# A change to a kernel

A Trainium2 kernel in raw Bass. Each change is traced through the code before it is run; then its result is given, and at the end why.

## The inputs

The reference program's inputs, by name, type and shape:

~~~text
L0_attn_x: float32 [4, 512, 128]
L0_attn_W_state: float32 [128, 128]
L0_attn_b_state: float32 [128]
L0_attn_W_gate: float32 [128, 128]
L0_attn_b_gate: float32 [128]
L0_ffn_ln1_w: float32 [128]
L0_ffn_ln1_b: float32 [128]
L0_ffn_in_proj_w: float32 [384, 128]
L0_ffn_in_proj_b: float32 [384]
L0_ffn_out_proj_w: float32 [128, 128]
L0_ffn_out_proj_b: float32 [128]
L0_ffn_ln2_w: float32 [128]
L0_ffn_ln2_b: float32 [128]
L0_ffn_router_w: float32 [8, 128]
L0_ffn_w1: float32 [8, 128, 256]
L0_ffn_w2: float32 [8, 256, 128]
L1_attn_w_qkv: float32 [128, 3072]
L1_attn_b_qkv: float32 [3072]
L1_attn_w_out: float32 [1024, 128]
L1_attn_b_out: float32 [128]
L1_ffn_Wp1: float32 [128, 128]
L1_ffn_bp1: float32 [128]
L1_ffn_Wp2: float32 [128, 8]
L1_ffn_bp2: float32 [8]
L1_ffn_W1: float32 [8, 128, 256]
L1_ffn_b1: float32 [8, 256]
L1_ffn_W2: float32 [8, 256, 128]
L1_ffn_b2: float32 [8, 128]
L1_ffn_Wo: float32 [128, 128]
L1_ffn_bo: float32 [128]
~~~

## The kernel

This version passes the check below. Parts that the changes do not touch are left out, as marked.

~~~python
from contextlib import ExitStack
import numpy as np
import concourse.bass as bass
from concourse import mybir
ALU = mybir.AluOpType
ACT = mybir.ActivationFunctionType
F32 = mybir.dt.float32
F32R = mybir.dt.float32r
I32 = mybir.dt.int32
X = mybir.AxisListType.X
P = 128
B, T, D = 4, 512, 128
CH = T // P
BD = B * D
H0, HD0 = 16, 8
E = 8
F = 256
FT = F // P
H1, HD1 = 16, 64
PAIRS = H1 // 2
UNIT = 256
UNITS = B * T // UNIT
TB = P // H1
KB = UNIT // TB
MB = KB // 4
VECTOR_SPREADS = (4, 6)
OB = MB // 2
EPS = 1e-5
NEG = -3.0e38
MASKED = -1.0e30
XNT_STEP = (0, 19, 28, 37)
PX_STEP = (0, 27, 35, 46)
ATT_EXP_STEP = (53, 69, 88, 105)
ATTT_STEP = (98, 120, 143, 168)
H2T_STEP = (134, 151, 174, 194)
ROUTER_EXP_STEP = 204
MOE_STEP = 207
MOE_PERIOD = 9
GATE_TANH_STEP = [MOE_STEP + MOE_PERIOD * c + 1 for c in range(CH)]
MOE_LAG = 20
FREE_US = 0.3
COPY_BANKS = 2
COPIES = ([(kind, c) for c in range(CH) for kind in ("xnT", "px")]
          + [("attT", 0), ("attT", 1), ("h2T", 0), ("attT", 2), ("h2T", 1), ("attT", 3), ("h2T", 2), ("h2T", 3)])
COPY_AT = {use: n for n, use in enumerate(COPIES)}
MISC_BANKS = 4
MISC = ([("bias", 0, 0)] + [("qkv", 0, b) for b in range(B)] + [("qkv", 1, b) for b in range(B)]
# ... lines 48 to 50 left out
MISC_AT = {use: n for n, use in enumerate(MISC)}
def build(nc, ins, out):
    with ExitStack() as ctx:
        def sb(name, *shape, dt=F32):
            return ctx.enter_context(nc.sbuf_tensor(name, list(shape), dt))
        def sem(name):
            return ctx.enter_context(nc.semaphore(name))
        bank = [ctx.enter_context(nc.psum_tensor(f"bank{i}", [P, 512], F32)) for i in range(8)]
        first = ExitStack()
        def first_sb(name, *shape):
            return first.enter_context(nc.sbuf_tensor(name, list(shape), F32))
# ... lines 62 to 94 left out
        def over(tensor, shape, first=0):
            flat = tensor[:]
            while len(flat.shape) > 2:
                free = "abcd"[:len(flat.shape) - 1]
                flat = flat.rearrange(f"p {' '.join(free)} -> p {' '.join(free[:-2])} ({free[-2]} {free[-1]})")
            names = "abcd"[:len(shape)]
            flat = flat[:, first:first + int(np.prod(shape))]
            return flat.rearrange(f"p ({' '.join(names)}) -> p {' '.join(names)}", **dict(zip(names, shape)))
# ... lines 103 to 115 left out
        heads_words = sb("heads_words", P, CH * B * 3 * D + CH * 10 * D)
# ... lines 117 to 208 left out
        xc = sb("xc", P, UNIT)
        posb = sb("posb", P, PAIRS, P)
        vt = over(xn_tok, (2, H1 * HD1))
        vb = over(w2, (KB, HD1))
        sc1 = over(heads_words, (KB, H1), CH * B * 3 * D + UNIT * H1)
        m1 = over(heads_words, (3, KB), CH * B * 3 * D + UNIT * H1 + KB * H1)
        pex = over(w1, (4, 4, P)).rearrange("p r k (t g) -> p r k t g", t=TB)
        ptT = over(heads_words, (2, 4, P))
        onT = over(z_tok, (UNIT, PAIRS))
        v_dram = nc.dram_tensor("v_by_token", (2, P, H1 * HD1), F32, kind="Internal").ap()
        S, TR, O, PR = bank[0:2], bank[2:4], [bank[4], bank[7]], bank[5:7]
        FB = [bank[2], bank[3], bank[4], bank[7]]
        YB = [bank[0], bank[1], bank[7], bank[4]]
        QB = [bank[5], bank[2], bank[4], bank[5]]
        KB4 = [bank[6], bank[3], bank[7], bank[6]]
        VB = [bank[0], bank[1], bank[6], bank[5]]
        w_split = sem("w_qkv_split")
        halves_ready = sem("unit_split")
        empty_unit = sem("empty_unit_ready")
        masks_in = sem("masks_loaded")
        xc_ready = sem("unit_staged")
        posb_ready = sem("positions_ready")
        q_ready = sem("q_projected")
        q_free = sem("q_copied")
        k_ready = sem("k_projected")
# ... lines 234 to 241 left out
        sc_max = sem("block_scores_ready")
        sc_sub = sem("unit_scores_centred")
        sc_exp = sem("unit_exp_ready")
        prob = sem("unit_probs_ready")
        small = sem("softmax_step")
        small_split = sem("split_step")
        spread_v = sem("vector_spread_probs")
        spread_p = sem("gpsimd_spread_probs")
        turned = sem("probs_turned")
# ... lines 251 to 258 left out
        def tile_of(t, n):
            return t[:].rearrange("p c b d -> p (c b) d")[:, bass.ds(n, 1), :].rearrange("p a d -> p (a d)")
        def wait_spread(engine, u, m):
            if m in VECTOR_SPREADS:
                engine.wait_ge(spread_v, len(VECTOR_SPREADS) * u + VECTOR_SPREADS.index(m) + 1)
            else:
                others = [n for n in range(MB) if n not in VECTOR_SPREADS]
                engine.wait_ge(spread_p, len(others) * u + others.index(m) + 1)
        def copy_of(n, half, h):
            src = O[n % 2][half * HD1:(half + 1) * HD1, :].rearrange("p (k t q h) -> p k t q h", k=4, t=TB, h=2)
            dst = onT[h * HD1:(h + 1) * HD1, n * 64:(n + 1) * 64, :].rearrange("p (k j t) q -> p k j (t q)", k=4, j=2)
            return dst[:, :, half, :], src[:, :, :, :, h].rearrange("p k t q -> p k (t q)")
        block = ctx.enter_context(nc.Block())
        def misc_bank(use):
            return bank[3 + MISC_AT[use] % MISC_BANKS]
        def turn_bank(c):
            return bank[7] if c < CH - 1 else bank[1]
        def copy_bank(use):
            return bank[1 + COPY_AT[use] % COPY_BANKS]
        @block.sync
        def _(sp):
# ... lines 280 to 297 left out
            for dst, name in ((qT, "mask_q"), (kT, "mask_k")):
                sp.dma_start(dst[HD1:P].rearrange("p (k t) h -> p k (t h)", t=TB),
                             ins[name].unsqueeze(1).broadcast_to(wide)).then_inc(masks_in, 16)
            sp.wait_ge(empty_unit, 1)
            sp.wait_ge(xn2T_done, 1)
            sp.dma_start(xc[:], xn2T[:, 0, :]).then_inc(xc_ready, 16)
            def v_store():
                sp.dma_start(v_dram.rearrange("b p n -> p b n"), vt[:]).then_inc(v_out, 16)
            def v_load():
                sp.dma_start(vb[:], v_dram.rearrange("b (k t) (g d) -> (t g) (b k) d", t=TB, d=HD1)
                             ).then_inc(v_in, 16)
            def y_store(u):
                sp.dma_start(out[bass.ds(u, 1), :, :, :].rearrange("u b p d -> p (u b) d"),
                             s_all[:].rearrange("p c b d -> p (c b) d")[:, bass.ds(2 * u, 2), :]).then_inc(d_out, 16)
# ... lines 312 to 323 left out
            with sp.Fori(0, UNITS - 1) as u:
# ... lines 325 to 330 left out
                sp.wait_ge(v_out, u * 16 + 32)
                sp.wait_ge(pvd, u * MB + MB + 2)
                sp.sem_inc(vb_free, 1)
                v_load()
                sp.wait_ge(y_done, 2 * u + 2)
                y_store(u)
            sp.wait_ge(v_in, 16 * UNITS)
            sp.wait_ge(xc_ready, 16 * (UNITS + 1))
            sp.wait_ge(y_done, 2 * UNITS)
            y_store(UNITS - 1)
            sp.wait_ge(d_out, 16 * UNITS)
        N_EARLY, N_MOE, N_LATE = 7 * 16, 2 * 16, 12 * 16
        @block.gpsimd
        def _(gp):
            nc.gpsimd.memset(ident[:], 0.0).then_inc(ident_zero, 1)
            nc.gpsimd.memset(exps[:], -0.5).then_inc(consts, 1)
            gp.wait_ge(ident_zero, 1)
            nc.gpsimd.affine_select(out=ident[:], in_=ident[:], compare_op=ALU.not_equal, fill=1.0, base=0,
                                    pattern=[[-1, P]], channel_multiplier=1).then_inc(consts, 1)
            nc.gpsimd.memset(zero_state[:], 0.0).then_inc(consts, 1)
            for e in range(E):
                nc.gpsimd.memset(falling[:, e:e + 1], float(E - e)).then_inc(consts, 1)
            gp.wait_ge(consts, 3)
            steps = [0]
            def own(ins_):
                steps[0] += 1
                ins_.then_inc(pool, 1)
                gp.wait_ge(pool, steps[0])
            def deviation(ln, c):
                gp.wait_ge(var_ready, ln * CH + c + 1)
                nc.gpsimd.tensor_tensor(rstd[:, ln, c, :], var[:, ln, c, :], exps[:], ALU.pow).then_inc(rstd_ready, 1)
            def second_norm(c):
                gp.wait_ge(rstd_ready, c + 1)
                own(nc.gpsimd.tensor_tensor(again[:, c, :], mv[:, 0, c, :, 1], rstd[:, 0, c, :], ALU.mult))
                own(nc.gpsimd.tensor_tensor(again[:, c, :], again[:, c, :], rstd[:, 0, c, :], ALU.mult))
                own(nc.gpsimd.tensor_scalar(again[:, c, :], again[:, c, :], EPS, None, ALU.add))
                nc.gpsimd.tensor_tensor(again[:, c, :], again[:, c, :], exps[:], ALU.pow).then_inc(again_ready, 1)
            deviation(0, 0)
            gp.wait_ge(d_early, N_EARLY)
            nc.gpsimd.tensor_copy(ln1_b[:], cols0[:, 2:3].broadcast_to([P, P])).then_inc(ln1_b_ready, 1)
            nc.gpsimd.memset(sc[:], MASKED).then_inc(consts, 1)
            second_norm(0)
# ... lines 373 to 377 left out
            def qk_products(c):
                gp.wait_ge(misc_free, MISC_AT[("qkv", c, B - 1)] + 1)
                n = 0
                for s in range(B):
                    q = qkv[:, c, s:s + 1, 0:D].broadcast_to([P, s + 1, D])
                    ins_ = nc.gpsimd.tensor_tensor(prod[:, c, n:n + s + 1, :], q, qkv[:, c, 0:s + 1, D:2 * D], ALU.mult)
                    n += s + 1
                ins_.then_inc(qk_prod, 1)
            def pv_products(c):
                gp.wait_ge(prob_ready, c + 1)
                n = 0
                for s in range(B):
                    for u in range(s + 1):
                        prb = sc[:, c, s, u, :].unsqueeze(2).broadcast_to([P, H0, HD0])
                        dst = att[:, c, 0, :] if s == 0 else prod[:, c, n, :]
                        ins_ = nc.gpsimd.tensor_tensor(
                            dst.rearrange("p (h d) -> p h d", h=H0), prb,
                            qkv[:, c, u, 2 * D:3 * D].rearrange("p (h d) -> p h d", h=H0), ALU.mult)
                        n += 1
                ins_.then_inc(pv_prod, 1)
            def plus_bias(c):
                gp.wait_ge(normed, c + 1)
                nc.gpsimd.tensor_tensor(
                    xnb[:, c], xn_tok[:, c], rows0[:, 3 * D:4 * D].unsqueeze(1).broadcast_to([P, B, D]),
                    ALU.add).then_inc(xnb_ready, 1)
            plus_bias(0)
            plus_bias(1)
# ... lines 405 to 417 left out
            deviation(1, 3)
            gp.wait_ge(d_late, N_LATE)
            nc.gpsimd.tensor_scalar(w_out[:], w_out[:], 0.5, None, ALU.mult).then_inc(halved, 1)
            nc.gpsimd.tensor_scalar(rows1[:, 0:D], rows1[:, 0:D], 0.5, None, ALU.mult).then_inc(halved, 1)
            def positions_of(chunk):
                nc.gpsimd.tensor_tensor(posb[:], chunk.broadcast_to([P, PAIRS, P]),
                                        bqk[:, 1, :].unsqueeze(2).broadcast_to([P, PAIRS, P]),
                                        ALU.add).then_inc(posb_ready, 1)
            positions_of(pos[:, 0:1, :])
            nc.gpsimd.memset(xn2T[:, UNITS, :], 0.0).then_inc(empty_unit, 1)
            for c in range(CH):
                deviation(2, c)
                gp.wait_ge(normed, 2 * CH + c + 1)
                if c == 0:
                    gp.wait_ge(bc_done, 1)
                nc.gpsimd.tensor_tensor(
                    xnb2[:, c], xn2_tok[:, c], rows1[:, D:2 * D].unsqueeze(1).broadcast_to([P, B, D]),
                    ALU.add).then_inc(xnb2_ready, 1)
            def spread_pool(u, m):
                gp.wait_ge(turned, u * MB + m + 1)
                nc.gpsimd.tensor_tensor(
                    pex[:, m % 4], sc1[:, 4 * m:4 * m + 4, :].unsqueeze(2).broadcast_to([P, 4, TB, H1]),
                    own_token[:].unsqueeze(1).unsqueeze(3).broadcast_to([P, 4, TB, H1]), ALU.mult).then_inc(spread_p, 1)
            def output(u, b):
                s = tile_of(s_all, 2 * u + b)
                gp.wait_ge(s_free, 2 * u + b + 3)
                nc.gpsimd.tensor_tensor(s, s, tile_of(z1, 2 * u + b), ALU.mult).then_inc(gated, 1)
                gp.wait_ge(gated, 2 * u + b + 1)
                nc.gpsimd.tensor_tensor(s, s, tile_of(x_tok, 2 * u + b), ALU.add).then_inc(y_done, 1)
            gp.wait_ge(k_free, 4)
            positions_of(pos[:, 1:2, :])
            with gp.Fori(0, UNITS - 1) as u:
                gp.wait_ge(prob, u + 1)
                for m in range(4):
                    spread_pool(u, m)
                gp.wait_ge(k_free, 4 * u + 8)
                positions_of(pos[:, bass.ds(u + 2, 1), :])
                spread_pool(u, 5)
                spread_pool(u, 7)
                output(u, 0)
                output(u, 1)
            gp.wait_ge(prob, UNITS)
            for m in range(MB):
                if m not in VECTOR_SPREADS:
                    spread_pool(UNITS - 1, m)
            for b in range(2):
                output(UNITS - 1, b)
        @block.tensor
        def _(pe):
            def fill(use):
                n = MISC_AT[use]
                if n >= MISC_BANKS:
                    pe.wait_ge(misc_free, n - MISC_BANKS + 1)
                return misc_bank(use)
            def turn(dst, src):
                for b in range(B):
                    mm = pe.transpose(dst[:, b * P:(b + 1) * P], src[:, b, :], ident[:])
                return mm
            def fill_copy(use):
                n = COPY_AT[use]
                if n >= COPY_BANKS:
                    pe.wait_ge(copied, n - COPY_BANKS + 1)
                return copy_bank(use)
            def turn_xn(c):
                pe.wait_ge(normed, c + 1)
                turn(fill_copy(("xnT", c)), xn_tok[:, c]).then_inc(copy_ready, 1)
            def proj_px(c):
                dst = fill_copy(("px", c))
                pe.wait_ge(copied, COPY_AT[("xnT", c)] + 1)
                pe.matmul(dst[:], w_state[:], xnT[:, c].rearrange("p b t -> p (b t)"),
                          start=True, stop=True).then_inc(copy_ready, 1)
            def per_token(use, lhs, rhs, n):
                dst = fill(use)
                for b in range(B):
                    mm = pe.matmul(dst[:, b * n:(b + 1) * n], lhs[:, b, :], rhs, start=(b == 0), stop=(b == B - 1),
                                   skip_group_check=True)
                mm.then_inc(misc_ready, 1)
            def heads(c):
                for b in range(B):
                    pe.matmul(fill(("qkv", c, b))[:, 0:3 * D], xnT[:, c, b, :], w_in[:],
                              start=True, stop=True).then_inc(misc_ready, 1)
            def turn_att(c):
                pe.wait_ge(att_ready, c + 1)
                turn(fill_copy(("attT", c)), att[:, c]).then_inc(copy_ready, 1)
            def gate(c):
                per_token(("gate", c, 0), xnT[:, c], w_gate[:], D)
            def proj(c):
                pe.wait_ge(copied, COPY_AT[("attT", c)] + 1)
                per_token(("proj", c, 0), attT[:, c], w_op[:], D)
            def turn_h2(c):
                pe.wait_ge(normed, CH + c + 1)
                turn(fill_copy(("h2T", c)), z_tok[:, c]).then_inc(copy_ready, 1)
            def router(c):
                pe.wait_ge(copied, COPY_AT[("h2T", c)] + 1)
                per_token(("router", c, 0), h2T[:, c], w_router[:], E)
# ... lines 513 to 547 left out
            def hidden(i):
                c, e = divmod(i, E)
                for f in range(FT):
                    n = FT * i + f
                    if n < 4:
                        pe.wait_ge(misc_free, len(MISC))
                        pe.wait_ge(copied, len(COPIES))
                    else:
                        pe.wait_ge(hg_ready, n - 3)
                    pe.matmul(bank[1 + n % 4][:], w1[:, (e * F + f * P):(e * F + (f + 1) * P)],
                              h2T[:, c].rearrange("p b t -> p (b t)"), start=True, stop=True).then_inc(hm_ready, 1)
            def mix_out(i):
                e = i % E
                pe.wait_ge(hg_ready, FT * (i + 1))
                if i >= 2:
                    pe.wait_ge(y_free, i - 1)
                for f in range(FT):
                    for b in range(B):
                        mm = pe.matmul(bank[5 + i % 2][:, b * D:(b + 1) * D],
                                       hg[:, (FT * i + f) % 4, b * P:(b + 1) * P], w2[:, e, f, :],
                                       start=(f == 0 and b == 0), stop=(f == FT - 1), skip_group_check=True)
                mm.then_inc(y_ready, 1)
            def turn_state(c):
                pe.wait_ge(chain_state, (c + 1) * P)
                if c:
                    pe.wait_ge(xn2T_done, c)
                turn(turn_bank(c), state[:, c]).then_inc(sT_ready, 1)
            def turn_xn2(c):
                pe.wait_ge(normed, 2 * CH + c + 1)
                pe.wait_ge(sT_free, c + 1)
                turn(turn_bank(c), xn2_tok[:, c]).then_inc(xn2T_ready, 1)
# ... lines 579 to 589 left out
            def w_parts(part, cols):
                return w_hi[:, part, cols], w_lo[:, part, cols]
            def product(dst, left, right, start, stop):
                pairs = [(left[0], right[0]), (left[0], right[1]), (left[1], right[0])]
                for n, (lhs, rhs) in enumerate(pairs):
                    mm = pe.matmul(dst, lhs, rhs, start=start and n == 0, stop=stop and n == 2, skip_group_check=True)
                return mm
# ... lines 597 to 631 left out
            def scores(u, m, first=False):
                if not first or m >= 2:
                    pe.wait_ge(sc_max, u * MB + m - 1)
                for i in range(4):
                    cols = slice((4 * m + i) * TB, (4 * m + i + 1) * TB)
                    mm = pe.matmul(S[m % 2][:, i * P:(i + 1) * P], qT[:, cols, :].rearrange("p t h -> p (t h)"),
                                   kT[:, cols, :].rearrange("p t h -> p (t h)"),
                                   start=(i == 0), stop=(i == 3), skip_group_check=True)
                mm.then_inc(score, 1)
            def turn_probs(u, m, last=False):
                wait_spread(pe, u, m)
                if m == 0 and not last:
                    pe.wait_ge(q_free, 4 * u + 6)
                if m == 1 and not last:
                    pe.wait_ge(k_free, 4 * u + 6)
                pe.wait_ge(tcopy, u * MB + m + 1)
                for i in range(4):
                    mm = pe.transpose(TR[m % 2][:, i * P:(i + 1) * P],
                                      pex[:, m % 4, i].rearrange("p t g -> p (t g)"), ident[:])
                mm.then_inc(turned, 1)
            def values(u, last=False):
                for m in range(MB):
                    if m and m + 1 < MB:
                        turn_probs(u, m + 1)
                    if m == MB - 1:
                        attention_out(u, 0, last)
                    if m == 0:
                        pe.wait_ge(v_in, u * 16 + 16)
                    pe.wait_ge(tcopy, u * MB + m + 3)
                    if m % 2 == 0:
                        pe.wait_ge(even_copied, u * OB + m // 2 + 1)
                        pe.wait_ge(odd_copied, u * OB + m // 2 + 1)
                    if not last and m == 0:
                        pe.wait_ge(q_free, 4 * u + 7)
                    if not last and m == 2:
                        pe.wait_ge(k_free, 4 * u + 7)
                    for i in range(4):
                        half, col = i % 2, 2 * (m % 2) + i // 2
                        mm = pe.matmul(O[m // 2 % 2][half * HD1:(half + 1) * HD1, col * P:(col + 1) * P],
                                       vb[:, 4 * m + i, :], ptT[:, m % 2, i], start=(col == 0), stop=(col == 3),
                                       skip_group_check=True)
                    mm.then_inc(pvd, 1)
                    if not last and m in (1, 3):
                        project_v(u + 1, 2 + m // 2)
            def attention_out(u, b, last=False):
                pe.wait_ge(even_copied, u * OB + 2 * b + 4)
                pe.wait_ge(odd_copied, u * OB + 2 * b + 4)
                if last:
                    pe.wait_ge(s_free, 2 * u + b + 1)
                else:
                    pe.wait_ge(v_free, 4 * u + 8 - b)
                for p in range(PAIRS):
                    mm = pe.matmul(PR[b][:, 0:D], onT[:, b * P:(b + 1) * P, p], w_out[:, p, :],
                                   start=(p == 0), stop=(p == PAIRS - 1))
                mm.then_inc(s_ready, 1)
# ... lines 687 to 725 left out
            for b in range(B):
# ... lines 727 to 734 left out
                mm.then_inc(r_ready, 1)
            pe.wait_ge(sc_max, MB)
            for b in range(B):
                pe.wait_ge(r_done, b + 1)
# ... lines 739 to 747 left out
            with pe.Fori(0, UNITS - 1) as u:
                project_heads(u + 1, 0, (0, 1))
                project_heads(u + 1, 1, (0, 1))
                project_heads(u + 1, 0, (2, 3))
                project_v(u + 1, 0)
                project_v(u + 1, 1)
                project_heads(u + 1, 1, (2,))
                turn_probs(u, 0)
                project_heads(u + 1, 1, (3,))
                turn_probs(u, 1)
                values(u)
                for m in range(MB):
                    scores(u + 1, m)
                    if m == 1:
                        attention_out(u, 1)
            turn_probs(UNITS - 1, 0, last=True)
            turn_probs(UNITS - 1, 1, last=True)
            values(UNITS - 1, last=True)
            attention_out(UNITS - 1, 1, last=True)
        @block.scalar
        def _(act):
            def halves(t):
                return t.rearrange("p b t -> p (b t)")
            def copy_half(use, h, dst, bias=None, scale=1.0):
                c = use[1]
                if h == 0:
                    act.wait_ge(copy_ready, COPY_AT[use] + 1)
                cols = slice(h * 256, (h + 1) * 256)
                o, i = halves(dst[:, c])[:, cols], copy_bank(use)[:, cols]
                ins_ = (nc.scalar.copy(o, i) if bias is None else
                        nc.scalar.activation(o, i, ACT.Identity, bias=bias, scale=scale))
                if h:
                    ins_.then_inc(copied, 1)
            def side(t):
                for c in range(CH):
                    for h in range(2):
# ... lines 784 to 791 left out
                        if t == GATE_TANH_STEP[c] + 2 * h:
                            act.wait_ge(misc_free, MISC_AT[("gate", c, 0)] + 1)
                            cols = slice(2 * h, 2 * h + 2)
                            o = nc.scalar.activation(tg[:, c, cols], tg[:, c, cols], ACT.Tanh, scale=0.5)
                            if h:
                                o.then_inc(tg_ready, 1)
                        if t == MOE_STEP + MOE_PERIOD * E * (c + 1) + MOE_LAG + 2 * h:
                            act.wait_ge(z_ready, c + 1)
                            cols = slice(2 * h, 2 * h + 2)
                            o = nc.scalar.activation(tz[:, c, cols], x1[:, c, cols], ACT.Tanh, scale=0.5)
                            if h:
                                o.then_inc(tz_ready, 1)
                    if t == ATT_EXP_STEP[c]:
                        act.wait_ge(sc_ready, c + 1)
                        nc.scalar.activation(sc[:, c].rearrange("p a b h -> p (a b h)"),
                                             sc[:, c].rearrange("p a b h -> p (a b h)"), ACT.Exp,
                                             scale=float(HD0) ** -0.5).then_inc(pe_ready, 1)
                if t == ROUTER_EXP_STEP:
                    act.wait_ge(lg_ready, 1)
                    nc.scalar.activation(ex[:], ex[:], ACT.Exp).then_inc(ex_ready, 1)
                i, r = divmod(t - MOE_STEP, MOE_PERIOD)
                if 0 <= i < CH * E and r in (0, 2, 4, 6):
                    n, h = FT * i + r // 4, r // 2 % 2
                    if h == 0:
                        act.wait_ge(hm_ready, n + 1)
                        if n >= 4:
                            act.wait_ge(y_ready, n // 2 - 1)
                    cols = slice(h * 256, (h + 1) * 256)
                    o = nc.scalar.activation(hg[:, n % 4, cols], bank[1 + n % 4][:, cols], ACT.Gelu)
                    if h:
                        o.then_inc(hg_ready, 1)
            act.wait_ge(consts, 3)
            nc.scalar.activation(zero_state[:], zero_state[:], ACT.Tanh)
            act.wait_ge(d_early, N_EARLY)
            for h in range(2):
                copy_half(("xnT", 0), h, xnT)
            for h in range(2):
                copy_half(("px", 0), h, px, cols0[:, 0:1])
            for t in range(T):
                act.wait_ge(chain_sum, t + 1)
                nc.scalar.activation(state[:, t // P, :, t % P], bank[0][:, 0:B], ACT.Tanh).then_inc(chain_state, 1)
                side(t)
            for t in range(T, MOE_STEP + MOE_PERIOD * E * CH + MOE_LAG + 3):
                side(t)
            def q_copy(u, quads):
                for quad in quads:
                    act.wait_ge(q_ready, 4 * u + quad + 1)
                    for j in range(2):
                        for h in range(2):
                            pair = 2 * quad + j
                            rows = slice(h * HD1, (h + 1) * HD1)
                            q = nc.scalar.activation(qT[0:HD1, :, 2 * pair + h], QB[quad][rows, j * UNIT:(j + 1) * UNIT],
                                                     ACT.Identity, bias=bq8[rows, pair:pair + 1],
                                                     scale=float(HD1) ** -0.5)
                    q.then_inc(q_free, 1)
            def even_copy(u, n):
                act.wait_ge(pvd, u * MB + 2 * n + 4)
                if n % 2 == 0:
                    act.wait_ge(s_ready, 2 * u + n // 2 + 1)
                for h in range(2):
                    dst, src = copy_of(n, 0, h)
                    o = nc.scalar.copy(dst, src)
                o.then_inc(even_copied, 1)
            def values(u):
                for m in range(MB):
                    act.wait_ge(turned, u * MB + m + 5)
                    act.wait_ge(pvd, u * MB + m + 1)
                    nc.scalar.copy(ptT[:, m % 2].rearrange("p k c -> p (k c)"), TR[m % 2][:]).then_inc(tcopy, 1)
                    if m >= 2 and m % 2 == 0:
                        even_copy(u, m // 2 - 1)
                even_copy(u, OB - 1)
            act.wait_ge(bc_done, 2)
            q_copy(0, range(4))
            act.wait_ge(p1_ready, 1)
            nc.scalar.activation(a1[:], bank[2][:, 0:B], ACT.Gelu, bias=b_p1[:]).then_inc(a1_ready, 1)
            for b in range(B):
                act.wait_ge(d_exp[b], 16)
                for f in range(FT):
                    n = b * FT + f
                    act.wait_ge(f_ready, n + 1)
                    nc.scalar.activation(hg1[:, b, f, :], FB[n % 4][:], ACT.Gelu,
                                         bias=ew[:, b, 2 * F + f:2 * F + f + 1]).then_inc(f_gelu, 1)
            for b in range(B):
                act.wait_ge(z1_ready, b + 1)
                nc.scalar.activation(tz1[:, :, b], z1[:, :, b], ACT.Tanh, scale=0.5).then_inc(tz1_ready, 1)
            act.sem_inc(tcopy, 2)
            act.sem_inc(even_copied, 2)
            with act.Fori(0, UNITS - 1) as u:
                q_copy(u + 1, (0,))
                act.wait_ge(sc_sub, u + 1)
                nc.scalar.activation(sc1[:], sc1[:], ACT.Exp).then_inc(sc_exp, 1)
                q_copy(u + 1, (1, 2, 3))
                values(u)
            act.wait_ge(sc_sub, UNITS)
            nc.scalar.activation(sc1[:], sc1[:], ACT.Exp).then_inc(sc_exp, 1)
            values(UNITS - 1)
        @block.vector
        def _(dve):
            count = [0]
            def own(ins_):
                count[0] += 1
                ins_.then_inc(vec, 1)
                return count[0]
            def stats_of(ln, c, src, b):
                own(nc.vector.bn_stats(stats[:, ln, c, b, :], src[:, c, b, :]))
            def aggr_of(ln, c, b, done):
                dve.wait_ge(vec, done)
                return own(nc.vector.bn_aggr(mv[:, ln, c, b, :], stats[:, ln, c, b, :]))
            def variance(ln, c, done):
                dve.wait_ge(vec, done)
                nc.vector.tensor_scalar(var[:, ln, c, :], mv[:, ln, c, :, 1], EPS, None, ALU.add).then_inc(var_ready, 1)
            def read(use):
                dve.wait_ge(misc_ready, MISC_AT[use] + 1)
                return misc_bank(use)
            def flat(t):
                return t.rearrange("p b t -> p (b t)")
            def ln_stats(ln, c, src):
                for b in range(B):
                    stats_of(ln, c, src, b)
                    yield 0.2
                base = count[0] - B
                for b in range(B):
                    last = aggr_of(ln, c, b, base + b + 1)
                    if b % 2:
                        yield 0.15
                variance(ln, c, last)
                yield 0.07
            def norm(ln, c, src, dst):
                dve.wait_ge(rstd_ready, ln * CH + c + 1)
                for b in range(B):
                    ins_ = nc.vector.tensor_scalar(dst[:, c, b, :], src[:, c, b, :], mv[:, ln, c, b, 0:1],
                                                   rstd[:, ln, c, b:b + 1], ALU.subtract, ALU.mult)
                    if b == B - 1:
                        ins_.then_inc(normed, 1)
                        if ln == 0 and c:
                            assert slot[0] < XNT_STEP[c], (c, slot)
                    yield 0.2
# ... lines 929 to 935 left out
            def until(t):
                while slot[0] < t:
                    yield None
# ... lines 939 to 969 left out
            def pause(steps):
                yield from until(slot[0] + steps)
            def evac_xn2T(c):
                dve.wait_ge(xn2T_ready, c + 1)
                for h in range(2):
                    ins_ = nc.vector.tensor_copy(xn2T[:, 2 * c + h, :], turn_bank(c)[:, h * UNIT:(h + 1) * UNIT])
                    if h:
                        ins_.then_inc(xn2T_done, 1)
                    yield 0.34
            def heads(c):
                dve.wait_ge(again_ready, c + 1)
                for b in range(B):
                    nc.vector.scalar_tensor_tensor(out=qkv[:, c, b, :], in0=read(("qkv", c, b))[:, 0:3 * D],
                                                   scalar=again[:, c, b:b + 1], in1=rows0[:, 0:3 * D],
                                                   op0=ALU.mult, op1=ALU.add).then_inc(misc_free, 1)
                    yield 0.47
            def att_scores(c):
# ... lines 987 to 1002 left out
            def att_probs(c):
                yield from until(ATT_EXP_STEP[c] + 1)
                dve.wait_ge(pe_ready, c + 1)
                last = own(nc.vector.tensor_reduce(rs0[:, c], sc[:, c].rearrange("p s u h -> p s h u"), X, ALU.add))
                yield 0.34
                dve.wait_ge(vec, last)
                last = own(nc.vector.reciprocal(rs0[:, c], rs0[:, c]))
                yield 0.47
                dve.wait_ge(vec, last)
                nc.vector.tensor_tensor(sc[:, c], sc[:, c], rs0[:, c].unsqueeze(2).broadcast_to([P, B, B, H0]),
                                        ALU.mult).then_inc(prob_ready, 1)
                yield 0.34
            def att_values(c):
                dve.wait_ge(pv_prod, c + 1)
                n = 1
                for s in range(1, B):
                    ins_ = nc.vector.tensor_reduce(att[:, c, s, :], prod[:, c, n:n + s + 1, :].rearrange("p u e -> p e u"),
                                                   X, ALU.add)
                    n += s + 1
                    if s < B - 1:
                        yield 0.2 + 0.13 * s
                ins_.then_inc(att_ready, 1)
                assert slot[0] < ATTT_STEP[c], (c, slot)
                yield 0.6
            def gate_sum(c):
                for h in range(2):
                    i = slice(2 * h, 2 * h + 2)
                    ins_ = nc.vector.tensor_tensor(
                        tg[:, c, i], read(("gate", c, 0))[:, h * 256:(h + 1) * 256].rearrange("p (b d) -> p b d", b=2),
                        rows0[:, 4 * D:5 * D].unsqueeze(1).broadcast_to([P, 2, D]), ALU.add)
                    if h:
                        ins_.then_inc(misc_free, 1)
                        assert slot[0] < GATE_TANH_STEP[c], (c, slot)
                    yield 0.34
            def attention_sum(c):
                dve.wait_ge(xnb_ready, c + 1)
                for h in range(2):
                    i = slice(2 * h, 2 * h + 2)
                    ins_ = nc.vector.tensor_tensor(flat(x1[:, c, i]), read(("proj", c, 0))[:, h * 256:(h + 1) * 256],
                                                   flat(xnb[:, c, i]), ALU.add)
                    if h:
                        ins_.then_inc(misc_free, 1)
                    yield 0.34
                dve.wait_ge(misc_free, MISC_AT[("proj", c, 0)] + 1)
                yield from ln_stats(1, c, x1)
            def second(c):
                yield from norm(1, c, x1, z_tok)
                assert slot[0] < H2T_STEP[c], (c, slot)
            def logits(c):
                ins_ = nc.vector.tensor_copy(lg[:, c * B:(c + 1) * B, :],
                                             read(("router", c, 0))[:, 0:B * E].rearrange("p (b e) -> p b e", b=B))
                ins_.then_inc(misc_free, 1)
                yield 0.1
            def side():
# ... lines 1057 to 1109 left out
                def wide(v):
                    return v.unsqueeze(2).broadcast_to([P, CH * B, E])
# ... lines 1112 to 1114 left out
                dve.wait_ge(vec, m)
                nc.vector.tensor_tensor(ex[:], lg[:], wide(r16[:, 0]), ALU.subtract).then_inc(lg_ready, 1)
                assert slot[0] <= ROUTER_EXP_STEP, slot
                yield 0.2
                def first_max(src, top, n, hot):
                    m = own(nc.vector.tensor_tensor(hot[:], src[:], wide(top), ALU.is_equal))
                    dve.wait_ge(vec, m)
                    m = own(nc.vector.tensor_tensor(hot[:], hot[:], fall, ALU.mult))
                    yield 0.2
                    dve.wait_ge(vec, m)
                    m = own(nc.vector.tensor_reduce(r16[:, n], hot[:], X, ALU.max))
                    dve.wait_ge(vec, m)
                    own(nc.vector.tensor_tensor(hot[:], hot[:], wide(r16[:, n]), ALU.is_equal))
                    yield 0.2
# ... lines 1129 to 1150 left out
                def constants():
                    dve.wait_ge(d_late, N_LATE)
                    nc.vector.tensor_scalar(rows1[:, D:2 * D], rows1[:, D:2 * D], 0.3, None, ALU.mult).then_inc(bc_done, 1)
                    yield 0.2
                    nc.vector.tensor_scalar(bq8[:], bqk[:, 0, :], float(HD1) ** -0.5, None, ALU.mult).then_inc(bc_done, 1)
                    yield 0.2
                spare = constants()
# ... lines 1158 to 1187 left out
            for t in range(T):
# ... lines 1189 to 1195 left out
                if t and t % P == 0:
                    dve.wait_ge(copied, COPY_AT[("px", t // P)] + 1)
                nc.vector.tensor_tensor(bank[0][:, 0:B], px[:, t // P, :, t % P], prev, ALU.add).then_inc(chain_sum, 1)
                slot[0] = t
                budget = min(budget + FREE_US, FREE_US)
# ... lines 1201 to 1208 left out
            def k_copy(u, quad, halves=(0, 1)):
                dve.wait_ge(k_ready, 4 * u + quad + 1)
                if quad == 0:
                    dve.wait_ge(posb_ready, u + 1)
                for h in halves:
                    rows = slice(h * HD1, (h + 1) * HD1)
                    pairs = slice(2 * quad, 2 * quad + 2)
                    for b in range(2):
                        k = nc.vector.tensor_tensor(
                            kT[0:HD1, b * P:(b + 1) * P, 4 * quad + h:4 * quad + h + 3:2].rearrange("p t j -> p j t"),
                            KB4[quad][rows, :].rearrange("p (j b t) -> p j b t", j=2, b=2)[:, :, b, :],
                            posb[rows, pairs, :], ALU.add)
                if halves[-1] == 1:
                    k.then_inc(k_free, 1)
            def v_copy(u, n):
                b, half = divmod(n, 2)
                cols = slice(half * 512, (half + 1) * 512)
                dve.wait_ge(v_ready, 4 * u + n + 1)
                nc.vector.tensor_tensor(vt[:, b, cols], VB[n][:], bv_row[:, cols], ALU.add).then_inc(v_free, 1)
            def per_block(t):
                return t.unsqueeze(2).broadcast_to([P, KB, H1])
            def block_scores(u, m):
                dve.wait_ge(score, u * MB + m + 1)
                nc.vector.tensor_reduce(sc1[:, 4 * m:4 * m + 4, :],
                                        S[m % 2][:].rearrange("p (k t g) -> p k g t", k=4, t=TB), X, ALU.max
                                        ).then_inc(sc_max, 1)
            def centre(u):
                dve.wait_ge(sc_max, u * MB + MB)
                nc.vector.tensor_reduce(m1[:, 0], sc1[:], X, ALU.max).then_inc(small, 1)
                dve.wait_ge(small, u * 3 + 1)
                nc.vector.tensor_tensor(sc1[:], sc1[:], per_block(m1[:, 0]), ALU.subtract).then_inc(sc_sub, 1)
            def probs(u):
                dve.wait_ge(sc_exp, u + 1)
                nc.vector.tensor_reduce(m1[:, 1], sc1[:], X, ALU.add).then_inc(small, 1)
                dve.wait_ge(small, u * 3 + 2)
                nc.vector.reciprocal(m1[:, 2], m1[:, 1]).then_inc(small, 1)
                dve.wait_ge(small, u * 3 + 3)
                nc.vector.tensor_tensor(sc1[:], sc1[:], per_block(m1[:, 2]), ALU.mult).then_inc(prob, 1)
            def spread_vector(u, m):
                if m == VECTOR_SPREADS[0]:
                    dve.wait_ge(prob, u + 1)
                dve.wait_ge(turned, u * MB + m + 1)
                nc.vector.tensor_tensor(
                    pex[:, m % 4], sc1[:, 4 * m:4 * m + 4, :].unsqueeze(2).broadcast_to([P, 4, TB, H1]),
                    own_token[:].unsqueeze(1).unsqueeze(3).broadcast_to([P, 4, TB, H1]), ALU.mult).then_inc(spread_v, 1)
            def odd_copy(u, n):
                dve.wait_ge(pvd, u * MB + 2 * n + 4)
                if n % 2 == 0:
                    dve.wait_ge(s_ready, 2 * u + n // 2 + 1)
                for h in range(2):
                    dst, src = copy_of(n, 1, h)
                    o = nc.vector.tensor_copy(dst, src)
                o.then_inc(odd_copied, 1)
            def output(u, b):
                dve.wait_ge(s_ready, 2 * u + b + 3)
                nc.vector.tensor_tensor(tile_of(s_all, 2 * u + b), PR[b][:, 0:D], rows1[:, 0:D],
                                        ALU.add).then_inc(s_free, 1)
            for _ in evac_xn2T(CH - 2):
                pass
# ... lines 1268 to 1283 left out
            dve.wait_ge(vec, m)
            m = own(nc.vector.tensor_tensor(eq, lgs, rt[:, 2, :, 0:1].broadcast_to([1, B, E]), ALU.is_equal))
            dve.wait_ge(vec, m)
            m = own(nc.vector.tensor_tensor(eq, eq, falling[0:1, :].unsqueeze(1).broadcast_to([1, B, E]), ALU.mult))
            dve.wait_ge(vec, m)
            m = own(nc.vector.tensor_reduce(rt[:, 3, :, 0], eq, X, ALU.max))
            dve.wait_ge(vec, m)
            nc.vector.tensor_scalar(sel[:], rt[:, 3, :, 0], -1.0, float(E), ALU.mult, ALU.add).then_inc(sel_ready, 1)
            v_copy(0, 2)
            v_copy(0, 3)
            for m in range(MB):
                block_scores(0, m)
            centre(0)
            def split_unit(n):
                dve.wait_ge(xc_ready, n * 16 + 32)
                nc.vector.tensor_copy(xc_hi[:], xc[:]).then_inc(small_split, 1)
                dve.wait_ge(small_split, n + 1)
                nc.vector.tensor_tensor(xc_lo[:], xc[:], xc_hi[:].bitcast(F32), ALU.subtract).then_inc(halves_ready, 1)
            dve.wait_ge(v_ready, 4)
            dve.wait_ge(xnb2_ready, CH)
            for n in range(6):
                part, cols = n // 2, slice(n % 2 * 512, (n % 2 + 1) * 512)
                m = own(nc.vector.tensor_copy(w_hi[:, part, cols], w_qkv[:, part, cols]))
                dve.wait_ge(vec, m)
                nc.vector.tensor_tensor(w_lo[:, part, cols], w_qkv[:, part, cols], w_hi[:, part, cols].bitcast(F32),
                                        ALU.subtract).then_inc(w_split, 1)
            split_unit(0)
            for b in range(B):
                dve.wait_ge(d_exp[b], 16)
                dve.wait_ge(r_ready, b + 1)
                nc.vector.tensor_scalar(rT[:, b, :], bank[5 + b % 2][:], ew[:, b, 2 * F + 2:2 * F + 3], None,
                                        ALU.add).then_inc(r_done, 1)
            dve.sem_inc(s_free, 2)
            dve.wait_ge(xnb2_ready, CH)
            for b in range(B):
                dve.wait_ge(o_ready, b + 1)
                nc.vector.scalar_tensor_tensor(out=z1[:, :, b, :], in0=YB[b][:].rearrange("p (c d) -> p c d", c=CH),
                                               scalar=0.3, in1=xnb2[:, :, b, :], op0=ALU.mult, op1=ALU.add).then_inc(z1_ready, 1)
            for b in range(B):
                dve.wait_ge(tz1_ready, b + 1)
                nc.vector.scalar_tensor_tensor(out=z1[:, :, b], in0=tz1[:, :, b], scalar=1.0, in1=z1[:, :, b],
                                               op0=ALU.add, op1=ALU.mult)
            dve.wait_ge(halved, 2)
            dve.sem_inc(odd_copied, 2)
            def unit(u, last=False):
                if last:
                    probs(u)
                else:
                    k_copy(u + 1, 0, (0,))
                    probs(u)
                    k_copy(u + 1, 0, (1,))
                    k_copy(u + 1, 1)
                    k_copy(u + 1, 2)
                    k_copy(u + 1, 3)
                    dve.wait_ge(v_out, u * 16 + 16)
                    v_copy(u + 1, 0)
                    v_copy(u + 1, 1)
                for n in range(OB):
                    if n < len(VECTOR_SPREADS):
                        spread_vector(u, VECTOR_SPREADS[n])
                    odd_copy(u, n)
                    if not last and n < 2:
                        v_copy(u + 1, 2 + n)
                output(u, 0)
                if last:
                    output(u, 1)
                    return
                split_unit(u + 1)
                for m in range(MB):
                    if m == 0:
                        wait_spread(dve, u, VECTOR_SPREADS[-1])
                        wait_spread(dve, u, MB - 1)
                    block_scores(u + 1, m)
                    if m == 1:
                        output(u, 1)
                centre(u + 1)
            with dve.Fori(0, UNITS - 1) as u:
                unit(u)
            unit(UNITS - 1, last=True)
def positions():
    p = np.arange(T, dtype=np.float32)[:, None]
    div = np.exp(np.arange(0, HD1, 2, dtype=np.float32) * np.float32(-(np.log(10000.0) / HD1))).astype(np.float32)
    ang = (p * div).astype(np.float32)
    pe = np.zeros((T, HD1), np.float32)
    pe[:, 0::2] = np.sin(ang)
    pe[:, 1::2] = np.cos(ang)
    both = np.concatenate([pe.T, pe.T], 0).reshape(P, CH, P)
    return np.concatenate([both.repeat(2, 1), both[:, :1]], 1)
def block_masks():
    own = np.zeros((HD1, TB, H1), np.float32)
    own[np.arange(TB), np.arange(TB)] = 1.0
    others = np.zeros_like(own)
    others[:TB] = np.where(own[:TB] == 1.0, 0.0, MASKED)
    return own.reshape(HD1, P), others.reshape(HD1, P)
def kernel(**inputs):
# ... lines 1379 to 1381 left out
    def rows(*vs):
        return np.broadcast_to(np.concatenate(vs)[None, :], (P, sum(v.size for v in vs)))
# ... lines 1384 to 1412 left out
    for name, v in data.items():
        v = np.ascontiguousarray(v)
        arrays[f"in_{name}"] = v
        ins[name] = nc.dram_tensor(f"in_{name}", v.shape, mybir.dt.from_np(v.dtype), kind="ExternalInput").ap()
    out = nc.dram_tensor("out_x", (UNITS, 2, P, D), F32, kind="ExternalOutput").ap()
# ... lines 1418 to 1421 left out
~~~

## The check

Each version is built for the chip and then run in the instruction-level simulator with its race detector on. The run must end, and the outputs must be finite and agree with the reference within bounds. A version can fail by a data race, a semaphore race, a deadlock, NaN or inf, wrong values, a read of memory that it has not written, or a refusal by the build. The simulator fills memory that was never written with NaN and refuses most reads of bytes that still belong to an earlier tile.

## Change 1, to the kernel above

~~~diff
--- before.py
+++ after.py
@@ -218,6 +218,7 @@
         v_dram = nc.dram_tensor("v_by_token", (2, P, H1 * HD1), F32, kind="Internal").ap()
         S, TR, O, PR = bank[0:2], bank[2:4], [bank[4], bank[7]], bank[5:7]
         FB = [bank[2], bank[3], bank[4], bank[7]]
+        HALVES = [slice(0, KB // 2), slice(KB // 2, KB)]
         YB = [bank[0], bank[1], bank[7], bank[4]]
         QB = [bank[5], bank[2], bank[4], bank[5]]
         KB4 = [bank[6], bank[3], bank[7], bank[6]]
@@ -447,16 +448,17 @@
             gp.wait_ge(k_free, 4)
             positions_of(pos[:, 1:2, :])
             with gp.Fori(0, UNITS - 1) as u:
-                gp.wait_ge(prob, u + 1)
+                gp.wait_ge(prob, 2 * u + 1)
                 for m in range(4):
                     spread_pool(u, m)
+                gp.wait_ge(prob, 2 * u + 2)
                 gp.wait_ge(k_free, 4 * u + 8)
                 positions_of(pos[:, bass.ds(u + 2, 1), :])
                 spread_pool(u, 5)
                 spread_pool(u, 7)
                 output(u, 0)
                 output(u, 1)
-            gp.wait_ge(prob, UNITS)
+            gp.wait_ge(prob, 2 * UNITS)
             for m in range(MB):
                 if m not in VECTOR_SPREADS:
                     spread_pool(UNITS - 1, m)
@@ -758,7 +760,7 @@
                 values(u)
                 for m in range(MB):
                     scores(u + 1, m)
-                    if m == 1:
+                    if m == MB // 2 - 1:
                         attention_out(u, 1)
             turn_probs(UNITS - 1, 0, last=True)
             turn_probs(UNITS - 1, 1, last=True)
@@ -844,6 +846,9 @@
                                                      ACT.Identity, bias=bq8[rows, pair:pair + 1],
                                                      scale=float(HD1) ** -0.5)
                     q.then_inc(q_free, 1)
+            def exponential(u, h):
+                act.wait_ge(sc_sub, 2 * u + h + 1)
+                nc.scalar.activation(sc1[:, HALVES[h]], sc1[:, HALVES[h]], ACT.Exp).then_inc(sc_exp, 1)
             def even_copy(u, n):
                 act.wait_ge(pvd, u * MB + 2 * n + 4)
                 if n % 2 == 0:
@@ -877,13 +882,13 @@
             act.sem_inc(tcopy, 2)
             act.sem_inc(even_copied, 2)
             with act.Fori(0, UNITS - 1) as u:
+                exponential(u, 0)
                 q_copy(u + 1, (0,))
-                act.wait_ge(sc_sub, u + 1)
-                nc.scalar.activation(sc1[:], sc1[:], ACT.Exp).then_inc(sc_exp, 1)
+                exponential(u, 1)
                 q_copy(u + 1, (1, 2, 3))
                 values(u)
-            act.wait_ge(sc_sub, UNITS)
-            nc.scalar.activation(sc1[:], sc1[:], ACT.Exp).then_inc(sc_exp, 1)
+            exponential(UNITS - 1, 0)
+            exponential(UNITS - 1, 1)
             values(UNITS - 1)
         @block.vector
         def _(dve):
@@ -1226,27 +1231,30 @@
                 dve.wait_ge(v_ready, 4 * u + n + 1)
                 nc.vector.tensor_tensor(vt[:, b, cols], VB[n][:], bv_row[:, cols], ALU.add).then_inc(v_free, 1)
             def per_block(t):
-                return t.unsqueeze(2).broadcast_to([P, KB, H1])
+                return t.unsqueeze(2).broadcast_to([P, KB // 2, H1])
             def block_scores(u, m):
                 dve.wait_ge(score, u * MB + m + 1)
                 nc.vector.tensor_reduce(sc1[:, 4 * m:4 * m + 4, :],
                                         S[m % 2][:].rearrange("p (k t g) -> p k g t", k=4, t=TB), X, ALU.max
                                         ).then_inc(sc_max, 1)
-            def centre(u):
-                dve.wait_ge(sc_max, u * MB + MB)
-                nc.vector.tensor_reduce(m1[:, 0], sc1[:], X, ALU.max).then_inc(small, 1)
-                dve.wait_ge(small, u * 3 + 1)
-                nc.vector.tensor_tensor(sc1[:], sc1[:], per_block(m1[:, 0]), ALU.subtract).then_inc(sc_sub, 1)
+            def centre(u, h):
+                k = HALVES[h]
+                dve.wait_ge(sc_max, u * MB + (h + 1) * MB // 2)
+                nc.vector.tensor_reduce(m1[:, 0, k], sc1[:, k], X, ALU.max).then_inc(small, 1)
+                dve.wait_ge(small, u * 5 + h + 1)
+                nc.vector.tensor_tensor(sc1[:, k], sc1[:, k], per_block(m1[:, 0, k]), ALU.subtract).then_inc(sc_sub, 1)
+            def sums(u, h):
+                dve.wait_ge(sc_exp, 2 * u + h + 1)
+                nc.vector.tensor_reduce(m1[:, 1, HALVES[h]], sc1[:, HALVES[h]], X, ALU.add).then_inc(small, 1)
             def probs(u):
-                dve.wait_ge(sc_exp, u + 1)
-                nc.vector.tensor_reduce(m1[:, 1], sc1[:], X, ALU.add).then_inc(small, 1)
-                dve.wait_ge(small, u * 3 + 2)
+                dve.wait_ge(small, u * 5 + 4)
                 nc.vector.reciprocal(m1[:, 2], m1[:, 1]).then_inc(small, 1)
-                dve.wait_ge(small, u * 3 + 3)
-                nc.vector.tensor_tensor(sc1[:], sc1[:], per_block(m1[:, 2]), ALU.mult).then_inc(prob, 1)
+                dve.wait_ge(small, u * 5 + 5)
+                for k in HALVES:
+                    nc.vector.tensor_tensor(sc1[:, k], sc1[:, k], per_block(m1[:, 2, k]), ALU.mult).then_inc(prob, 1)
             def spread_vector(u, m):
                 if m == VECTOR_SPREADS[0]:
-                    dve.wait_ge(prob, u + 1)
+                    dve.wait_ge(prob, 2 * u + 2)
                 dve.wait_ge(turned, u * MB + m + 1)
                 nc.vector.tensor_tensor(
                     pex[:, m % 4], sc1[:, 4 * m:4 * m + 4, :].unsqueeze(2).broadcast_to([P, 4, TB, H1]),
@@ -1293,7 +1301,9 @@
             v_copy(0, 3)
             for m in range(MB):
                 block_scores(0, m)
-            centre(0)
+                if m == MB // 2 - 1:
+                    centre(0, 0)
+            centre(0, 1)
             def split_unit(n):
                 dve.wait_ge(xc_ready, n * 16 + 32)
                 nc.vector.tensor_copy(xc_hi[:], xc[:]).then_inc(small_split, 1)
@@ -1326,11 +1336,12 @@
             dve.wait_ge(halved, 2)
             dve.sem_inc(odd_copied, 2)
             def unit(u, last=False):
-                if last:
-                    probs(u)
-                else:
+                sums(u, 0)
+                if not last:
                     k_copy(u + 1, 0, (0,))
-                    probs(u)
+                sums(u, 1)
+                probs(u)
+                if not last:
                     k_copy(u + 1, 0, (1,))
                     k_copy(u + 1, 1)
                     k_copy(u + 1, 2)
@@ -1348,15 +1359,16 @@
                 if last:
                     output(u, 1)
                     return
-                split_unit(u + 1)
                 for m in range(MB):
                     if m == 0:
                         wait_spread(dve, u, VECTOR_SPREADS[-1])
                         wait_spread(dve, u, MB - 1)
                     block_scores(u + 1, m)
-                    if m == 1:
+                    if m == MB // 2 - 1:
+                        split_unit(u + 1)
+                        centre(u + 1, 0)
                         output(u, 1)
-                centre(u + 1)
+                centre(u + 1, 1)
             with dve.Fori(0, UNITS - 1) as u:
                 unit(u)
             unit(UNITS - 1, last=True)
~~~

### Trace

1. The diff, hunk by hunk:
 - `HALVES` = slices 0:16 and 16:32, since KB = 256/8 = 32.
 - GpSimd: `prob` waits become 2u+1 and 2u+2; the tail waits for 2·UNITS.
 - TensorE: `attention_out(u, 1)` moves from m == 1 to m == 3 (MB = 8).
 - ScalarE: new `exponential(u, h)` on half of `sc1`; the first one goes before `q_copy(u + 1, (0,))`, the second after it.
 - VectorE: `centre`, `sums` and `probs` work by halves. `small` goes from 3 to 5 per unit; `sc_sub`, `sc_exp` and `prob` go to 2 per unit.
 - VectorE prologue: `centre(0, 0)` after m = 3, `centre(0, 1)` at the end.
 - `unit`: `sums(u, 0)` before the first `k_copy`, then `sums(u, 1)` and `probs(u)`.
 - Loop tail: `split_unit(u + 1)` and `output(u, 1)` move to m == 3, with `centre(u + 1, 0)` between them.

2. Shapes. `sc1` is [P, 32, 16], `m1` is [P, 3, 32]. `sc1[:, k]` is [P, 16, 16], and reducing over X gives [P, 16], the shape of `m1[:, 0, k]`. `per_block` broadcasts [P, 16] to [P, 16, 16], as `KB // 2` says. The maximum and the sum run over the last axis only, separately for each block index, so splitting the block axis changes no value. The operands are fp32 SBUF on VectorE and ScalarE. `reciprocal(m1[:, 2], m1[:, 1])` spans both halves, written by `sums(u, 0)` and `sums(u, 1)`.

3. Does `centre(u, 0)` read only finished scores? It waits for `u * MB + (h + 1) * MB // 2`: 8u+4 for h = 0, 8u+8 for h = 1. `block_scores` m writes blocks 4m to 4m+3, so m = 0..3 fill 0:16 and the fourth `sc_max` of the unit gives 8u+4. For unit 0: 4 and 8; unit 7: 60 and 64. The wait is placed right after m = 3, when that increment is already issued, so it can end.

4. `small` counts. Unit u starts at 5u: `centre(u, 0)` makes 5u+1 and waits for it, `centre(u, 1)` 5u+2 likewise, the sums make 5u+3 and 5u+4, `probs` waits for 5u+4, and the reciprocal makes 5u+5, which is waited for. Unit 0: 1, 2, 3, 4, 5. Unit 3: 16 to 20. Unit 7: 36 to 40. Can the wait for 5u+4 be met by something else? Only VectorE increments `small`, in its strict FIFO (the Trainium skill's tensor engine page), and the next unit's `centre` comes after the reciprocal's wait. The count names one increment.

5. The Trainium skill on the VectorE warns that the pipeline drain does not make a same-engine read after a write safe. Such pairs here: maximum to subtract has the `small` wait; sums to reciprocal wait 5u+4; reciprocal to multiply wait 5u+5; subtract to sum goes through `sc_sub`, ScalarE and `sc_exp`; `block_scores` to maximum waits on `sc_max`; multiply to `spread_vector` waits on `prob` 2u+2. Rewriting row 0 of `m1` in the next unit follows `sc_exp` of both halves, which follows `sc_sub`. Row 1 is rewritten after 5u+5. Row 2 is rewritten after `spread_vector(u, 4)` waited for `prob` 2u+2.

6. `sc_sub` and `sc_exp`. ScalarE waits for 2u+1, exponentiates 0:16, then waits for 2u+2 and does 16:32. `sums(u, h)` waits for 2u+h+1. Unit 7: 15 and 16, supplied by the two calls after the loop. Does an early exponential of half 0 touch bytes VectorE is working on? On `sc1` and `m1` VectorE then works only in `block_scores` 4..7 or `centre(u, 1)`, on 16:32 and `m1[:, 0, 16:32]`. Disjoint, so nothing conflicts.

7. `prob` and the spreads. Multiply h = 0 gives 2u+1, h = 1 gives 2u+2. GpSimd after 2u+1 runs m = 0..3, reading `sc1` blocks 0..15, half 0 exactly, while VectorE may still multiply half 1. m = 5 and 7 read blocks 20..23 and 28..31 after 2u+2. VectorE m = 4 and 6 come after 2u+2. The tail waits for 16 = 2·8, and 16 increments exist. No other printed consumer keeps the old `prob` count.

8. Overwriting `sc1` for unit u+1. Before `block_scores(u + 1, 0)` VectorE still waits for `spread_v` 2u+2 and for the m = 7 entry of `spread_p`, 6u+6. The new `centre(u + 1, 0)` comes after these, so no spread of unit u still reads half 0.

9. Does the moved `attention_out(u, 1)` lock against the moved `output(u, 1)`? TensorE issues scores 0..3; scores 3 wait for `sc_max` 8(u+1)+2, supplied by `block_scores` 0 and 1. Then comes attention, then scores 4, which wait for 8(u+1)+3. VectorE needs scores 0..3 for its m = 3, then splits, centres half 0 and waits for `s_ready` 2u+4. The attention needs `even_copied`/`odd_copied` 4u+6 and `v_free` 4u+7, all from before VectorE's score loop. It completes, VectorE goes on to m = 4, and no cycle forms.

10. Bank 6. `PR[1]` is also `VB[2]` and `KB4[0]`. `v_free` 4u+7 is the copy of V quarter 2 out of bank 6, so the attention writes after that read. `output(u, 1)` reads bank 6 after `s_ready`. The next K projection comes after scores 7 of the loop, which wait for `sc_max` 8(u+1)+6, i.e. `block_scores` 5, later in VectorE's queue than `output(u, 1)`. That order holds whatever the unprinted projection waits are.

11. `split_unit(u + 1)` overwrites `xc_hi`/`xc_lo`. It is still after `output(u, 0)`, whose `s_ready` 2u+3 follows the unit's projections on TensorE, where matmuls complete in order. Its load waits for 16(u+1)+32; it still precedes `output(u, 1)`, so Sync's `y_done` wait stands in the same relation. The next projections of TensorE come after all eight scores. Lines 325-330, `project_heads` and `project_v` are left out; the printed order gives them no new circular need.

12. ScalarE order. `exponential(u, 0)` needs `sc_sub` 2u+1 from the prologue or the preceding unit. `exponential(u, 1)` follows `q_copy(u + 1, (0,))`, which needs only TensorE's first projections. VectorE's `k_copy(u + 1, 0, (0,))` sits between the sums, and ScalarE does not need it for the second exponential. TensorE's turn of block 0 waits on `q_free` 4u+6, reached after both exponentials. `qT` overwrites stay behind scores through `q_ready`. No loop of waits.

13. Weighing: every count matches in the first, middle and last unit. The riskiest new access is GpSimd reading `sc1` 0:16 while VectorE multiplies 16:32; `gp.wait_ge(prob, 2 * u + 1)` and the exact 16-block boundary close it. The second is the later `output(u, 1)` on bank 6, closed by `s_ready` and the later `sc_max` waits. The residual risk is in unprinted waits. The forecast is that the version passes.

Verdict before the run: it passes the check (chance of passing: 92 in 100).

### Result

The version passed the check.

## Why change 1 passed

A near version failed with a data race:

~~~text
RaceCondition: Single-core race (core 0)
READ(heads_words) without proper synchronization with prior op WRITE(heads_words) which is Activation instruction #758, but this READ is only synchronized with Activation instructions through #757.
Prior Instruction I-3182 : ACT Activation wait:S[unit_scores_centred]>=R[Activation_tmp_3179] out=[dt.float32@heads_words_set+10240:[[11264, 128], [1, 256]]] in=[dt.float32@heads_words_set+10240:[[11264, 128], [1, 256]], 0, 1, 0] func=ActivationFunctionType.Exp  update:S[unit_exp_ready]++1
[cut]
~~~

From that version to this one:

~~~diff
--- before.py
+++ after.py
@@ -449,7 +449,8 @@
             positions_of(pos[:, 1:2, :])
             with gp.Fori(0, UNITS - 1) as u:
-                gp.wait_ge(prob, u + 1)
+                gp.wait_ge(prob, 2 * u + 1)
                 for m in range(4):
                     spread_pool(u, m)
+                gp.wait_ge(prob, 2 * u + 2)
                 gp.wait_ge(k_free, 4 * u + 8)
                 positions_of(pos[:, bass.ds(u + 2, 1), :])
@@ -458,5 +459,5 @@
                 output(u, 0)
                 output(u, 1)
-            gp.wait_ge(prob, UNITS)
+            gp.wait_ge(prob, 2 * UNITS)
             for m in range(MB):
                 if m not in VECTOR_SPREADS:
@@ -1254,5 +1255,5 @@
             def spread_vector(u, m):
                 if m == VECTOR_SPREADS[0]:
-                    dve.wait_ge(prob, u + 1)
+                    dve.wait_ge(prob, 2 * u + 2)
                 dve.wait_ge(turned, u * MB + m + 1)
                 nc.vector.tensor_tensor(
~~~

The place that could most easily have broken is the consumer side of `prob`. `probs(u)` now increments it twice per unit, so here GpSimd's release for unit u is `gp.wait_ge(prob, 2 * u + 1)`, and the second half has `gp.wait_ge(prob, 2 * u + 2)`. The order behind it is exponential, `sc_exp`, `sums`, reciprocal, multiply, `prob`.

The near version kept `u + 1`. At u = 1 that asks for 2, which unit 0's two multiplies already supply. GpSimd's preceding `output(0, 1)` waits for `s_free` 4, which VectorE gives right after `centre(1, 0)`, with no wait on the exponential. `spread_pool(1, 0)` can then read `sc1` too early.

The message fits. `sc1` starts at 4·4·3·128 + 256·16 = 10240, and I-3182 writes 256 words from there: the `Exp` of half 0, 16·16. The printed part of the message does not name the reader. It is likely the GpSimd spread, since VectorE has waited on `sc_exp` in `sums`. The trip u = 1 is also inferred. `wait_ge(prob, UNITS)` and the `spread_vector` wait carry the same stale count; their own failures are not run.

The deciding rule comes from the code: a `wait_ge` orders only what precedes the increment reaching its value, so doubling the increments requires rescaling every wait whose order no other wait already gives.

On a chip. No chip run of this version is shown, and a pass in the simulator leaves that open.

The trace in hindsight. Step 7 decided it: it matched `prob` 2u+1 and 2u+2 to blocks 0..15 and 16..31, and the tail's 16 to the 16 increments made. The near version's message supports exactly that concern. The recounts hold: `small` 36 to 40 in unit 7, `spread_p` 6u+6, `v_free` 4u+7, `sc_max` 8(u+1)+6. Step 11 leaned in part on lines left out, the load of `xc` and the projection functions, and said so. The pass settles those doubts for the simulator only.

To carry over. When a producer's step is split so that its semaphore rises twice per iteration, recompute every consumer's wait at iteration 1 and in the tail, and check that the awaited value cannot be met by the preceding iteration's increments.
